# A change to a kernel

A Trainium2 kernel in raw Bass. Each change is traced through the code before it is run; then its result is given, and at the end why.

## The inputs

From the reference program:

~~~python
kernel_name = 'mk_dlrm_tower_d1_rec_r8_135d03'
~~~

The reference program's inputs, by name, type and shape:

~~~text
dense_ctx: float32 [1024, 16]
ids: int32 [1024, 50]
tbl_0: float32 [1000, 300]
tbl_1: float32 [12500, 300]
tbl_2: float32 [1000, 300]
tbl_3: float32 [1000, 300]
tbl_4: float32 [1250, 300]
tbl_5: float32 [12500, 300]
tbl_6: float32 [1250, 300]
tbl_7: float32 [1000, 300]
tbl_8: float32 [1250, 300]
tbl_9: float32 [12500, 300]
tbl_10: float32 [1000, 300]
tbl_11: float32 [12500, 300]
tbl_12: float32 [1250, 300]
tbl_13: float32 [1250, 300]
tbl_14: float32 [1250, 300]
tbl_15: float32 [1250, 300]
tbl_16: float32 [1000, 300]
tbl_17: float32 [1000, 300]
tbl_18: float32 [12500, 300]
tbl_19: float32 [1000, 300]
tbl_20: float32 [1000, 300]
tbl_21: float32 [1000, 300]
tbl_22: float32 [1250, 300]
tbl_23: float32 [1000, 300]
tbl_24: float32 [1000, 300]
tbl_25: float32 [1000, 300]
tbl_26: float32 [1250, 300]
tbl_27: float32 [1000, 300]
tbl_28: float32 [12500, 300]
tbl_29: float32 [1000, 300]
tbl_30: float32 [1000, 300]
tbl_31: float32 [1250, 300]
tbl_32: float32 [1000, 300]
tbl_33: float32 [1000, 300]
tbl_34: float32 [1000, 300]
tbl_35: float32 [1250, 300]
tbl_36: float32 [1250, 300]
tbl_37: float32 [1250, 300]
tbl_38: float32 [1000, 300]
tbl_39: float32 [1250, 300]
tbl_40: float32 [1000, 300]
tbl_41: float32 [1250, 300]
tbl_42: float32 [1250, 300]
tbl_43: float32 [1250, 300]
tbl_44: float32 [1000, 300]
tbl_45: float32 [1000, 300]
tbl_46: float32 [1250, 300]
tbl_47: float32 [1250, 300]
tbl_48: float32 [1250, 300]
tbl_49: float32 [1250, 300]
r_label_embedding: float32 [1024, 200, 300]
W_top1: float32 [216, 512]
b_top1: float32 [512]
W_top2: float32 [512, 256]
b_top2: float32 [256]
W_top3: float32 [256, 1]
L0_rec_w1: float32 [300, 8]
L0_rec_b1: float32 [8]
L0_rec_w2: float32 [8, 1]
L0_rec_w3: float32 [300, 8]
L0_rec_b3: float32 [8]
L0_rec_w4: float32 [8, 1]
L0_rec_w5: float32 [600, 300]
L0_rec_b5: float32 [300]
L0_rec_w6: float32 [300, 300]
L0_rec_b6: float32 [300]
L0_rec_w7: float32 [44850, 300]
L0_rec_b7: float32 [300]
L0_rec_w8: float32 [600, 300]
L0_rec_b8: float32 [300]
L0_rec_v: float32 [300, 4]
~~~

## The kernel

This version passes the check below. Parts that the changes do not touch are left out, as marked.

~~~python
from contextlib import ExitStack
import numpy as np
import concourse.bass as bass
from concourse import mybir
F32 = mybir.dt.float32
I32 = mybir.dt.int32
ALU = mybir.AluOpType
ACT = mybir.ActivationFunctionType
AX_X = mybir.AxisListType.X
P = 128
BATCH, FIELDS, EMB, LABELS, RANK, HIDDEN = 1024, 50, 300, 200, 4, 8
CTX, TOP1, TOP2 = 16, 512, 256
TILES = BATCH // P
PAD = float(-2 ** 32 + 1)
DISTANCES = EMB // 2
FINE = 5
COARSE = DISTANCES // FINE
THIRD = P // 3
LEFT = EMB - 2 * P - THIRD
PARTS = [(0, COARSE, 0), (3, 5, 0), (1, COARSE, 0), (2, 1, 0), (3, 5, 5)]
PART_AT = [0, 30, 35, 65, 66]
PHASE_ROWS = [P, P, COARSE * LEFT, 3 * THIRD]
UNITS = sum(n for _, n, _ in PARTS)
CHUNKS = UNITS * FINE
STAGGER = PART_AT[2]
STARTS = [UNITS * (t // 2) + STAGGER * (t % 2) for t in range(TILES)]
ENDS = [at + UNITS for at in STARTS]
TOTAL = ENDS[-1]
RING = 3
PLACES = 3
HH = 448
FG = 10
NFG = FIELDS // FG
HALF = FG
HALVES = 2 * NFG
SLAB = 8
SLABS = LABELS // SLAB
SLOTS = 3
X_SLOTS = FIELDS // SLAB
END_SLOTS = X_SLOTS + SLOTS
OUT8 = 3
DIAGS = 5
JUNK = 4
LAB_FIELDS = SLOTS * SLAB
QC, QCN = 120, 2 * EMB // 120
EC, ECN = 100, EMB // 100
ZW = LABELS + CTX
ZC, ZCN = ZW // 2, 2
M1, M2 = TOP1 // P, TOP2 // P
CONSTS = 16
FILLS = (FINE + 1) // 2
CHAIN = 8
HEAD_ABS = FG
def active(u):
    return sorted((t for t in range(TILES) if STARTS[t] <= u < ENDS[t]), key=lambda t: t % 2)
def part_of(u):
    return sum(u % UNITS >= at for at in PART_AT) - 1
def part_count(u):
    return u // UNITS * len(PARTS) + part_of(u)
def phase_of(u):
    phase, _, first = PARTS[part_of(u)]
    return phase, u % UNITS - PART_AT[part_of(u)] + first
def rows_of(u):
    return PHASE_ROWS[phase_of(u)[0]]
def begins_part(u):
    return u % UNITS in PART_AT
def slots_of(u):
    slots = [t % 2 for t in active(u)]
    return slots[0], len(slots)
def hh_at(t):
    return t % 2 * 2 + t // 2 % 2
def gathers(t):
    return 16 * FG * (t // 2 + 1)
def wsums_before(t):
    return t * 2 * FIELDS - (FIELDS if t else 0)
COST = {"dots": 39, "wsums": 46, "slab": 32, "mask": 15, "normalise": 10, "pooled": 10}
CROSS, UNIT, GATHER, LOAD_W7, LOAD_SLAB = (0, 7, 14), (0, 28, 55), 145, 20, 33
FIRST_CROSS, GATHERED = 120, -350
def pool_items(t):
    return ([("dots", t, h) for h in range(HALVES)] + [("mask", t, 0), ("normalise", t, 0)]
            + [("wsums", t, h) for h in range(HALVES)] + [("pooled", t, 0)])
def plan():
    before, items, tail = [], [[] for _ in range(TOTAL)], []
    pool_ticks, loads = {}, [(0, "w7", u) for u in range(RING)]
    pool = [item for t in range(1, TILES) for item in pool_items(t)]
    slabs = [("slab", t, s) for t in range(TILES) for s in range(SLABS)]
    now = c = npool = abs_tick = mask_at = normalise_at = 0
    begun, ended = {}, {-1: FIRST_CROSS, -2: 0, -3: 0}
    landed, weighed, slab_end, slab_ready, switch = {}, {}, [], {}, None
    gather_end = GATHERED
    for t, j in [(1, j) for j in range(NFG)] + [(2, 0), (2, 1)]:
        gather_end += 125
        landed[t, j] = gather_end + 20
    def slot_free(n):
        if switch is not None and n >= switch:
            if n < switch + X_SLOTS:
                return weighed[TILES - 1, HALVES - 1]
            return slab_end[n - END_SLOTS]
        return slab_end[n - SLOTS] if n >= SLOTS else weighed.get((1, HALVES - 1), 1e9)
    while c < TOTAL or len(slab_end) < len(slabs):
        u, nslab, due, held = c - 1, len(slab_end), 1e9, False
        if c < TOTAL:
            due = FIRST_CROSS if c < 2 else begun[c - 2] + 0.45 * UNIT[len(active(c - 2))]
            held = npool < len(pool) and c > STARTS[pool[npool][1]] - 8
            if now >= due and not held:
                now = max(now, ended[c - RING]) + CROSS[len(active(c))]
                begun[c] = max(ended[c - 1], now + 15)
                ended[c] = begun[c] + UNIT[len(active(c))]
                if c + RING < TOTAL:
                    loads.append((ended[c], "w7", c + RING))
                c += 1
                continue
        here = before if c == 0 else items[u] if c < TOTAL else tail
        item, at = None, 1e9
        if npool < len(pool):
            item = kind, t, h = pool[npool]
            at = landed.get((t, h // 2), 1e9) if kind == "dots" else 0
            if (kind == "mask" and u < mask_at or kind == "normalise" and u < normalise_at
                    or kind == "pooled" and t > 1 and u < STARTS[t - 1] - 4):
                at = due
        slab, slab_at = None, 1e9
        if nslab < len(slabs):
            slab = slabs[nslab]
            if nslab not in slab_ready and slot_free(nslab) < 1e9:
                free = slot_free(nslab)
                loads.append((free, "slab", nslab))
                slab_ready[nslab] = max(free + 45, slab_ready.get(nslab - 1, 0) + LOAD_SLAB
                                        + LOAD_W7 * (c < TOTAL))
            slab_at = slab_ready.get(nslab, 1e9)
            if c < TOTAL and u < ENDS[slab[1]] + 4:
                slab_at = max(slab_at, due)
        wanted = max(0, (u - UNITS - 4) * 172 // (TOTAL - UNITS - 7))
        urgent = False
        if item:
            left = sum(COST[kind] for kind, t, _ in pool[npool:] if t == item[1])
            urgent = held or left > (STARTS[item[1]] - 9 - u) * (UNIT[2] - CROSS[2]) * 0.8
        if item and at <= now and (urgent or nslab >= wanted or slab_at > now):
            pass
        elif slab and slab_at <= now and (nslab < wanted + 4 or c == TOTAL):
            item = slab
        elif not (item and at <= now):
            now = min(when for when in (1e9 if held else due, at, slab_at) if when > now)
            continue
        here.append(item)
        kind, t, h = item
        now += COST[kind]
        if kind == "slab":
            slab_end.append(now)
            continue
        npool += 1
        assert u <= STARTS[t] - 8, (item, u)
        if kind == "dots" and h % 2 == 0:
            for n in range(h // 2 * FG, (h // 2 + 1) * FG):
                if t > 1 or n >= HEAD_ABS:
                    abs_tick = max(abs_tick + 1, (u + 1) * FINE)
                    pool_ticks[abs_tick] = [("abs", t, n)]
        if kind == "dots" and h == HALVES - 1:
            pool_ticks.setdefault((u + 1) * FINE + 1, []).append(("exp_scores", t, 0))
            mask_at = max(u + 1, abs_tick // FINE + 1)
        if kind == "mask":
            pool_ticks.setdefault((u + 1) * FINE, []).append(("exp_softmax", t, 0))
            normalise_at = u + 2
        if kind == "wsums":
            weighed[t, h] = now
            if h % 2 and t + 1 < TILES and (t + 1, h // 2) not in landed:
                gather_end = max(gather_end, now) + GATHER
                landed[t + 1, h // 2] = gather_end + 25
        if kind == "pooled" and t == TILES - 1:
            switch = (nslab + 2 * SLOTS - 1) // SLOTS * SLOTS
    loads.sort(key=lambda load: load[0])
    return before, items, tail, pool_ticks, [load[1:] for load in loads], switch
BEFORE, ITEMS, TAIL, POOL_TICKS, LOADS, SWITCH = plan()
LABELLED = {item[1]: u for u in range(TOTAL) for item in ITEMS[u] if item[::2] == ("slab", SLABS - 1)}
ROWS_OF = {"dots": HALF, "slab": SLAB}
ROWS_BEFORE, _rows = {}, JUNK
for _item in [("dots", 0, h) for h in range(HALVES)] + BEFORE + [i for u in ITEMS for i in u] + TAIL:
    ROWS_BEFORE[_item] = _rows
    _rows += ROWS_OF.get(_item[0], 0)
def slab_slot(n):
    if n < SWITCH:
        return n % SLOTS, n // SLOTS + 1
    turn, slot = divmod(n - SWITCH + SLOTS, END_SLOTS)
    return slot, turn + (SWITCH // SLOTS if slot < SLOTS else 1)
def schedule():
    at = {}
    for u in range(1, TOTAL):
        if begins_part(u):
            first = u - (9 if phase_of(u)[0] == 2 else 5)
            for n in range(FILLS):
                at[(first + n) * FINE + 2] = ("fill", u, n)
    for t in range(TILES):
        if t:
            at[(STARTS[t] - 7) * FINE + 2] = ("qt", t, 0)
            at[(STARTS[t] - 6) * FINE + 2] = ("h", t, 0)
        if ENDS[t] < TOTAL:
            at[ENDS[t] * FINE + 4] = ("f7t", t, 0)
            at[ENDS[t] * FINE + 8] = ("out8", t, 0)
    late = []
    tops = ("zt", "h1", "h2", "y")
    for t in range(TILES):
        tick = (LABELLED.get(t, TOTAL) + 1) * FINE + 2
        taken = sorted(at)
        while any(tick - 4 < k < tick + 19 for k in taken):
            tick += 1
        if tick + 16 > TOTAL * FINE:
            late.append(t)
            continue
        for n, name in enumerate(tops):
            at[tick + 4 * n] = (name, t, 0)
    end = [("f7t", TILES - 1, 0), ("out8", TILES - 1, 0)] + [(name, t, 0) for t in late for name in tops]
    copies = {}
    for tick, (name, of, n) in sorted(at.items()):
        if name == "f7t":
            copies.setdefault(tick - 2, []).append(("f7s", of, 0))
        if name == "fill" and phase_of(of)[0] >= 2:
            copies.setdefault(tick - 2, []).append(("dup", of, n))
        copies.setdefault(tick + (2 if name == "fill" else 3), []).append((name, of, n))
    return at, end, copies
BURSTS, END_BURSTS, COPIES = schedule()
def dlrm_tower(nc, ids, tables, labels, ctx_in, w_score, b_rep, w5, b5, w6, b67_in, w7, w8, b8,
               v_i, v_j, top1, bias1, top2, bias2, top3, ident_in, y_out):
    with ExitStack() as ctx:
        def sb(name, shape, dt=F32):
            return ctx.enter_context(nc.sbuf_tensor(name, shape, dt))
        def ps(name, shape):
            return ctx.enter_context(nc.psum_tensor(name, shape, F32))
        def sem(name):
            return ctx.enter_context(nc.semaphore(name))
# ... lines 229 to 233 left out
        bias1_sb = sb("bias1_sb", [P, M1])
        top2_sb = sb("top2_sb", [P, M1, TOP2])
        bias2_sb = sb("bias2_sb", [P, M2])
        top3_sb = sb("top3_sb", [P, M2])
        pads = sb("pads", [P, FIELDS])
        g_all = sb("g_all", [P, CHUNKS])
        score_u = sb("score_u", [P, 2, EMB + 1])
        narrow = sb("narrow", [1, 3 * EMB + 2 * P])
        b5_sb = narrow[:, 0:EMB]
        bias8 = narrow[:, EMB:2 * EMB]
        b8_sb = narrow[:, 2 * EMB:3 * EMB]
        ones = narrow[:, 3 * EMB:3 * EMB + P]
        y_sb = narrow[:, 3 * EMB + P:3 * EMB + 2 * P]
        ids_sb = sb("ids_sb", [P, TILES, FIELDS], I32)
        x = sb("x", [P, FIELDS, EMB])
        absum = sb("absum", [P, FIELDS])
        columns = sb("columns", [P, 4, 2])
        top, ntop, exsum, rsum = (columns[:, i, :] for i in range(4))
        abs_junk = sb("abs_junk", [P, 2, EMB], mybir.dt.bfloat16)
        score = sb("score", [P, 2, FIELDS])
        empty = sb("empty", [P, FIELDS], I32)
        ex = sb("ex", [P, 2, FIELDS])
        qa = sb("qa", [P, 2, 2, EMB])
        q = sb("q", [P, 2 * EMB])
        hh = sb("hh", [P, 4, HH])
        fine = sb("fine", [P, PLACES, FINE, 2 * P])
        dup = sb("dup", [P, 2, 2, P])
        picked = sb("picked", [P, RING, 2, P])
        prod = sb("prod", [P, RING, FINE, 2 * P])
        w7_sb = sb("w7_sb", [P, RING, FINE * EMB])
        out8 = sb("out8", [P, OUT8, EMB])
        big = sb("big", [P, 2 * ECN * P])
        small = sb("small", [P, EMB])
        qt = big[0:QC, 0:QCN * P]
        f7t, ht = (big[0:EC, n * ECN * P:(n + 1) * ECN * P] for n in range(2))
# ... lines 269 to 275 left out
        lab_flat = lab[:].rearrange("p k e -> p (k e)")
        at = [0]
        def early(rows, *dims):
            n = int(np.prod(dims))
            at[0] += n
            view = lab_flat[0:rows, LAB_FIELDS * EMB - at[0]:LAB_FIELDS * EMB - at[0] + n]
            return view.rearrange("p (a b) -> p a b", a=dims[0]) if len(dims) == 2 else view
        score_w = early(HIDDEN, 2, EMB + 1)
        score_v = early(HIDDEN, 2, P)
# ... lines 285 to 287 left out
        junk = sb("junk", [P, JUNK, EMB])
        z = sb("z", [P, TILES, ZW])
        acc = ps("acc", [P, 3, 512])
        coarse = ps("coarse", [P, 2, 512])
# ... lines 292 to 297 left out
        ids_loaded = sem("ids_loaded")
        gathered = [[sem(f"gathered{parity}_{j}") for j in range(NFG)] for parity in range(2)]
        abs_done = sem("abs_done")
        rows_done = sem("rows_done")
        exp1_done = sem("exp1_done")
        chain = sem("chain")
        ntop_ready = sem("ntop_ready")
        exp2_done = sem("exp2_done")
        wsum_done = sem("wsum_done")
        diag_ready = sem("diag_ready")
        diag_used = sem("diag_used")
        halves_added = sem("halves_added")
        q_ready = sem("q_ready")
# ... lines 311 to 325 left out
        def row_of(t, n):
            return lab[:, n, :] if t == 1 and n < LAB_FIELDS else x[:, n, :]
        def slab_place(slot):
            if slot < SLOTS:
                return lab[:, slot * SLAB:(slot + 1) * SLAB, :]
            return x[:, (slot - SLOTS) * SLAB:(slot - SLOTS + 1) * SLAB, :]
        def hh_cols(u, start, *tail):
            tiles = active(u)
            cols = hh[:, bass.ds(hh_at(tiles[0]), 1), bass.ds(start, 1)]
            step = hh_at(tiles[-1]) - hh_at(tiles[0])
            return bass.AP(tensor=cols.tensor, offset=cols.offset,
                           ap=[list(cols.ap[0]), [max(step, 1) * HH, len(tiles)]]
                           + [list(dim) for dim in tail])
        HEAD_BURSTS = [("qt", 0, 0), ("h", 0, 0)] + [("fill", 0, n) for n in range(FILLS)]
        steps_in_order = HEAD_BURSTS + [BURSTS[tick] for tick in sorted(BURSTS)] + END_BURSTS
        Q_TURNED = {t: 3 + steps_in_order.index(("qt", t, 0)) for t in range(TILES)}
        class Steps:
            def __init__(self):
                self.pe = self.copied = self.fine = self.out8 = 0
            def copy(self, name, u, n):
                if name == "fill":
                    self.fine += 1
                elif name == "out8":
                    self.out8 += 1
                elif name == "dup":
                    self.copied += len(range(2 * n, min(2 * n + 2, FINE)))
                else:
                    self.copied += {"f7s": 1, "qt": 2, "h": 2, "f7t": 2, "zt": 1, "h1": M1, "h2": M2,
                                    "y": 1}[name]
        block = ctx.enter_context(nc.Block())
        @block.sync
        def _(sp):
# ... lines 358 to 361 left out
            for dst, src in ((ident[:], ident_in), (w5_sb[:], w5), (b5_sb, b5), (w6t, w6), (b67, b67_in),
# ... lines 363 to 366 left out
                sp.dma_start(dst, src).then_inc(consts, 16)
            for kind, n in LOADS:
                if kind == "w7":
                    if n >= RING:
                        sp.wait_ge(unit_used, n - RING + 1)
                    sp.dma_start(w7_sb[:, n % RING, :], w7[n % UNITS]).then_inc(w7_loaded[n % RING], 16)
                    continue
                slot, _ = slab_slot(n)
                t, s = divmod(n, SLABS)
                if n < SLOTS:
                    sp.wait_ge(wsum_done, wsums_before(1) + 2 * SLAB * (n + 1))
                elif SWITCH <= n < SWITCH + X_SLOTS:
                    sp.wait_ge(wsum_done, wsums_before(TILES))
                else:
                    held = n - SLOTS if n < SWITCH else n - END_SLOTS
                    sp.wait_ge(rows_done, ROWS_BEFORE["slab", held // SLABS, held % SLABS] + SLAB)
                sp.dma_start(slab_place(slot).rearrange("p k e -> p (k e)"),
                             label_rows[t, :, s * SLAB * EMB:(s + 1) * SLAB * EMB]
                             ).then_inc(slab_loaded[slot], 16)
        @block.gpsimd
        def _(pool):
            pool.dma_start(ids_sb[:], ids.rearrange("(t p) n -> p t n", p=P)).then_inc(ids_loaded, 16)
            pool.wait_ge(ids_loaded, 16)
            def gather(t, n):
                pool.indirect_dma_start(
                    out=row_of(t, n), out_offset=None, in_=tables[n],
                    in_offset=bass.IndirectOffsetOnAxis(ap=ids_sb[:, t, n:n + 1], axis=0)
                ).then_inc(gathered[t % 2][n // FG], 16)
            for n in range(FIELDS):
                gather(0, n)
            pool.wait_ge(copied, ECN + 2)
            for n in range(LAB_FIELDS):
                gather(1, n)
            for n in range(LAB_FIELDS, FIELDS):
                if n == LAB_FIELDS or n % FG == 0:
                    used = (n // FG + 1) * FG
                    pool.wait_ge(wsum_done, used)
                    pool.wait_ge(diag_used, used)
                gather(1, n)
            pool.wait_ge(wsum_done, FIELDS)
            pool.wait_ge(diag_used, FIELDS)
            for t in range(2, TILES):
                for n in range(FIELDS):
                    if t > 2 and n % FG == 0 or t == 2 and n >= LAB_FIELDS and (n == LAB_FIELDS or n % FG == 0):
                        pool.wait_ge(wsum_done, wsums_before(t - 1) + 2 * FG * (n // FG + 1))
                    gather(t, n)
            for t in (TILES - 2, TILES - 1):
                for j in range(NFG):
                    pool.wait_ge(gathered[t % 2][j], gathers(t))
        @block.vector
        def _(dve):
            dve.memset(ones, 1.0).then_inc(filled, 1)
            dve.memset(pads[:], PAD).then_inc(filled, 1)
            for r in range(JUNK):
                dve.memset(junk[:, r, :], 0.0).then_inc(rows_done, 1)
            dve.wait_ge(consts, 16 * CONSTS)
            dve.tensor_tensor(v_rows[:, 0, :], v_rows[:, 0, :], v_rows[:, 1, :],
                              ALU.mult).then_inc(g_ready, 1)
            dve.wait_ge(g_ready, 1)
            dve.tensor_reduce(g_all[:], v_rows[:, 0, :].rearrange("p (n r) -> p n r", r=RANK),
                              AX_X, ALU.add).then_inc(g_ready, 1)
            dve.wait_ge(g_ready, 2)
            dve.wait_ge(filled, 2)
            dve.wait_ge(copied, 1)
            def row(count, in0, in1, out):
                dve.wait_ge(rows_done, count - JUNK + 1)
                dve.scalar_tensor_tensor(junk[:, count % JUNK, :], in0, 1.0, in1, ALU.mult, ALU.mult,
                                         accum_out=out).then_inc(rows_done, 1)
            def dots(t, half):
                if half % 2 == 0:
                    dve.wait_ge(gathered[t % 2][half // 2], gathers(t))
                for i in range(HALF):
                    n, head = (half * HALF + i) // 2, i % 2
                    row(ROWS_BEFORE["dots", t, half] + i, row_of(t, n), score_u[:, head, 0:EMB],
                        score[:, head, n:n + 1])
            def then(t, k):
                dve.wait_ge(chain, t * CHAIN + k)
            def mask(t):
                dve.wait_ge(abs_done, FIELDS * (t + 1))
                dve.tensor_scalar(empty[:], absum[:], 0.0, None, ALU.is_equal).then_inc(chain, 1)
                dve.wait_ge(exp1_done, 2 * (t + 1))
                then(t, 1)
                dve.memset(rsum, 0.0).then_inc(chain, 1)
                for head in range(2):
                    dve.copy_predicated(score[:, head, :], empty[:], pads[:]).then_inc(chain, 1)
                then(t, 4)
                dve.tensor_reduce(top, score[:], AX_X, ALU.max).then_inc(chain, 1)
                then(t, 5)
                dve.tensor_scalar(ntop, top, -1.0, None, ALU.mult).then_inc(ntop_ready, 1)
            def normalise(t):
                dve.wait_ge(exp2_done, 2 * (t + 1))
                dve.reciprocal(rsum, exsum).then_inc(chain, 1)
                then(t, 6)
                for head in range(2):
                    dve.tensor_scalar(ex[:, head, :], ex[:, head, :], rsum[:, head:head + 1], None,
                                      ALU.mult).then_inc(chain, 1)
                then(t, 8)
            def weigh(t, k, n, head, part):
                if k < 4:
                    dve.tensor_scalar(part, row_of(t, n), ex[:, head, n:n + 1], None,
                                      ALU.mult).then_inc(wsum_done, 1)
                else:
                    dve.wait_ge(wsum_done, wsums_before(t) + k - 3)
                    dve.scalar_tensor_tensor(part, row_of(t, n), ex[:, head, n:n + 1], part,
                                             ALU.mult, ALU.add).then_inc(wsum_done, 1)
            def wsums(t, half):
                for k in range(half * HALF, (half + 1) * HALF):
                    weigh(t, k, k // 2, k % 2, qa[:, k // 2 % 2, k % 2, :])
            def pooled(t):
                dve.wait_ge(wsum_done, wsums_before(t + 1))
                dve.wait_ge(pe_step, Q_TURNED[t - 1])
                dve.tensor_tensor(q[:].rearrange("p (h e) -> p h e", h=2), qa[:, 0], qa[:, 1],
                                  ALU.add).then_inc(q_ready, 1)
                dve.wait_ge(q_ready, t + 1)
            def wsums_even():
                for k in range(FIELDS):
                    weigh(0, k, k // 2 * 2, k % 2, qa[:, k // 2 % 2, k % 2, :])
            def pooled_with():
                dve.wait_ge(wsum_done, FIELDS)
                dve.tensor_tensor(qa[:, 0], qa[:, 0], qa[:, 1], ALU.add).then_inc(halves_added, 1)
                dve.wait_ge(halves_added, 1)
                dve.wait_ge(diag_used, FIELDS)
                dve.tensor_tensor(q[:].rearrange("p (h e) -> p h e", h=2),
                                  qa[:, 0], heads[:, :, 0:EMB], ALU.add).then_inc(q_ready, 1)
                dve.wait_ge(q_ready, 1)
            def cross(u):
# ... lines 493 to 502 left out
                dve.tensor_tensor(prod[0:rows, u % RING, :, slot * P:(slot + n) * P],
                                  fine[0:rows, part_count(u) % PLACES, :, slot * P:(slot + n) * P],
                                  window, ALU.mult).then_inc(cross_ready, 1)
            def slab(t, s):
                if s == 0:
                    dve.wait_ge(out8_ready, t + 1)
                slot, loads = slab_slot(t * SLABS + s)
                dve.wait_ge(slab_loaded[slot], 16 * loads)
                for k in range(SLAB):
                    row(ROWS_BEFORE["slab", t, s] + k, slab_place(slot)[:, k, :], out8[:, t % OUT8, :],
                        z[:, t, s * SLAB + k:s * SLAB + k + 1])
            def take(items):
                for kind, t, n in items:
                    if kind == "dots":
                        dots(t, n)
                    elif kind == "mask":
                        mask(t)
                    elif kind == "normalise":
                        normalise(t)
                    elif kind == "wsums":
                        wsums(t, n)
                    elif kind == "pooled":
                        pooled(t)
                    elif kind == "slab":
                        slab(t, n)
# ... lines 528 to 539 left out
        def _(pe):
            steps = Steps()
            def done(ins):
                ins.then_inc(pe_step, 1)
                steps.pe += 1
            def after_copies():
                pe.wait_ge(copied, steps.copied)
                if steps.fine:
                    pe.wait_ge(fine_ready, steps.fine)
                if steps.out8:
                    pe.wait_ge(out8_ready, steps.out8)
            def turn_coarse(u):
                pe.wait_ge(picked_ready, u + 1)
                if u >= 2:
                    pe.wait_ge(cross_ready, u - 1)
                rows = rows_of(u)
                for t in active(u):
                    last = pe.transpose(coarse[0:rows, u % 2, t % 2 * P:(t % 2 + 1) * P],
                                        picked[:, u % RING, t % 2, 0:rows], ident[:])
                last.then_inc(coarse_ready, 1)
            def turn_fine(u, n):
                phase, _ = phase_of(u)
                rows = PHASE_ROWS[phase]
                for m in range(2 * n, min(2 * n + 2, FINE)):
                    for t in active(u):
                        dst = misc[0:rows, (m % 2 * 2 + t % 2) * P:(m % 2 * 2 + t % 2 + 1) * P]
                        if phase < 2:
                            start = (EMB, P)[phase] - m
                            last = pe.transpose(dst, hh[:, hh_at(t), start:start + P], ident[:])
                        else:
                            last = pe.transpose(dst, dup[:, m % 2, t % 2, 0:rows], ident[:])
                done(last)
            def scratch(t):
                return acc[:, t % 3, :]
            def turn_q(t):
                pe.wait_ge(q_ready, t + 1)
                for c in range(QCN):
                    dst = scratch(t)[0:QC, c * P:(c + 1) * P] if c < 4 else misc[0:QC, 0:P]
                    last = pe.transpose(dst, q[:, c * QC:(c + 1) * QC], ident[:])
                done(last)
            def make_h(t):
                dst = scratch(t)[:, 0:EMB]
                for c in range(QCN):
                    pe.matmul(dst, qt[:, c * P:(c + 1) * P], w5_sb[:, c, :], start=c == 0, stop=False)
                done(pe.matmul(dst, ones, b5_sb, start=False, stop=True))
            def turn_f7(t):
                for c in range(ECN):
                    pe.transpose(scratch(t)[0:EC, c * P:(c + 1) * P], f7s[:, c * EC:(c + 1) * EC], ident[:])
                for c in range(ECN):
                    last = pe.transpose(misc[0:EC, c * P:(c + 1) * P],
                                        hh[:, hh_at(t), c * EC:(c + 1) * EC], ident[:])
                done(last)
            def make_out8(t):
                dst = scratch(t)[:, 0:EMB]
                for c in range(ECN):
                    pe.matmul(dst, ht[:, c * P:(c + 1) * P], w68[:, c, :], start=c == 0, stop=False)
                    pe.matmul(dst, f7t[:, c * P:(c + 1) * P], w8_sb[:, c, :], start=False, stop=False)
                done(pe.matmul(dst, ones, bias8, start=False, stop=True))
            def turn_z(t):
                pe.wait_ge(rows_done, ROWS_BEFORE["slab", t, SLABS - 1] + SLAB)
                for c in range(ZCN):
                    last = pe.transpose(misc[0:ZC, c * P:(c + 1) * P], z[:, t, c * ZC:(c + 1) * ZC], ident[:])
                done(last)
            def make_h1(bank):
                for m in range(M1):
                    for c in range(ZCN):
                        last = pe.matmul(acc[:, bank, m * P:(m + 1) * P], top1_sb[:, c, m * P:(m + 1) * P],
                                         zt[:, c * P:(c + 1) * P], start=c == 0, stop=c == ZCN - 1)
                done(last)
            def make_h2():
                for m in range(M2):
                    for c in range(M1):
                        last = pe.matmul(misc[:, m * P:(m + 1) * P], top2_sb[:, c, m * P:(m + 1) * P],
                                         h1t[:, c * P:(c + 1) * P], start=c == 0, stop=c == M1 - 1)
                done(last)
            def make_y():
                for c in range(M2):
                    last = pe.matmul(misc[0:1, 0:P], top3_sb[:, c:c + 1], h2t[:, c * P:(c + 1) * P],
                                     start=c == 0, stop=c == M2 - 1)
                done(last)
# ... lines 620 to 662 left out
            for k in range(FIELDS):
                n, head = k // 2 * 2 + 1, k % 2
                pe.wait_ge(diag_ready, k + 1)
                pe.matmul(heads[:, head, 0:EMB], diag[:, k % DIAGS, :], x[:, n, :],
                          start=k < 2, stop=k >= FIELDS - 2).then_inc(diag_used, 1)
            for name, of, n in HEAD_BURSTS:
                burst(name, of, n, 0)
# ... lines 670 to 692 left out
        def _(act):
            steps = Steps()
            def turned():
                steps.pe += 1
                act.wait_ge(pe_step, steps.pe)
            def copy(out, in_, func=ACT.Copy, **kw):
                act.activation(out, in_, func, **kw).then_inc(copied, 1)
            def pick_window(u):
                phase, k = phase_of(u)
# ... lines 702 to 705 left out
                else:
                    start, windows, width = ((2 * P + THIRD, COARSE, LEFT), (2 * P, 3, THIRD))[phase - 2]
                    cols = hh_cols(u, start + windows * FINE * k + 1, [FINE, windows], [1, width])
                    out = out[:, :, 0:windows * width].rearrange("p t (k n) -> p t k n", k=windows)
                if u >= RING:
                    act.wait_ge(coarse_ready, u - RING + 1)
                act.activation(out, cols, ACT.Copy).then_inc(picked_ready, 1)
            def repeat_fine(u, n):
                phase, _ = phase_of(u)
                slot, tiles = slots_of(u)
                start, width = ((2 * P + THIRD, LEFT), (2 * P, THIRD))[phase - 2]
                times = PHASE_ROWS[phase] // width
                for m in range(2 * n, min(2 * n + 2, FINE)):
                    cols = hh_cols(u, start - m, [0, times], [1, width])
                    copy(dup[:, m % 2, slot:slot + tiles, 0:times * width].rearrange(
                        "p t (k n) -> p t k n", k=times), cols)
            def copy_fine(u, n):
                rows = rows_of(u)
                slot, tiles = slots_of(u)
                ms = range(2 * n, min(2 * n + 2, FINE))
                made = misc[0:rows, 0:len(ms) * 2 * P].rearrange("p (m b) -> p m b", b=2 * P)
                act.activation(fine[0:rows, part_count(u) % PLACES, ms[0]:ms[-1] + 1,
                                    slot * P:(slot + tiles) * P],
                               made[:, :, slot * P:(slot + tiles) * P], ACT.Copy).then_inc(fine_ready, 1)
            def respond(name, of, n, bank):
                made = steps.copied
                if name == "f7s":
                    act.wait_ge(unit_used, ENDS[of])
                    copy(f7s, acc[:, of % 3, 0:EMB])
                elif name == "dup":
                    repeat_fine(of, n)
                else:
                    turned()
                if name == "fill":
# ... lines 740 to 743 left out
                elif name == "h":
                    copy(hh[:, hh_at(of), 0:EMB], acc[:, of % 3, 0:EMB])
                    copy(hh[:, hh_at(of), EMB:HH], acc[:, of % 3, 0:HH - EMB])
                    act.wait_ge(copied, made + 2)
                elif name == "f7t":
                    copy(f7t, acc[0:EC, of % 3, 0:ECN * P])
                    copy(ht, misc[0:EC, 0:ECN * P])
                elif name == "out8":
                    if of >= OUT8:
                        act.wait_ge(rows_done, ROWS_BEFORE["slab", of - OUT8, SLABS - 1] + SLAB)
                    act.activation(out8[:, of % OUT8, :], acc[:, of % 3, 0:EMB],
                                   ACT.Copy).then_inc(out8_ready, 1)
                elif name == "zt":
# ... lines 757 to 763 left out
                        copy(h2t[:, m * P:(m + 1) * P], misc[:, m * P:(m + 1) * P], ACT.Relu,
                             bias=bias2_sb[:, m:m + 1])
                elif name == "y":
                    if of:
                        act.wait_ge(y_stored, 16 * of)
                    copy(y_sb, misc[0:1, 0:P])
                    act.wait_ge(copied, made + 1)
                    act.dma_start(y_out[of * P:(of + 1) * P, :].rearrange("b o -> o b"),
                                  y_sb).then_inc(y_stored, 16)
                steps.copy(name, of, n)
            def sum_abs(t, n):
                act.wait_ge(gathered[t % 2][n // FG], gathers(t))
                if FIELDS * t + n >= 2:
                    act.wait_ge(abs_done, FIELDS * t + n - 1)
                act.activation(abs_junk[:, n % 2, :], row_of(t, n), ACT.Abs,
                               accum_out=absum[:, n:n + 1]).then_inc(abs_done, 1)
            def exp_scores(t):
                act.wait_ge(rows_done, ROWS_BEFORE["dots", t, HALVES - 1] + HALF)
                for head in range(2):
                    act.activation(score[:, head, :], score[:, head, :], ACT.Exp,
                                   bias=score_u[:, head, EMB:EMB + 1]).then_inc(exp1_done, 1)
            def exp_softmax(t):
                act.wait_ge(ntop_ready, t + 1)
                for head in range(2):
                    act.activation(ex[:, head, :], score[:, head, :], ACT.Exp,
                                   bias=ntop[:, head:head + 1],
                                   accum_out=exsum[:, head:head + 1]).then_inc(exp2_done, 1)
            def make_diags():
                act.wait_ge(chain, CHAIN)
                for k in range(FIELDS):
                    n, head = k // 2 * 2 + 1, k % 2
                    if k >= DIAGS:
                        act.wait_ge(diag_used, k - DIAGS + 1)
                    act.activation(diag[:, k % DIAGS, :], ident[:], ACT.Copy,
                                   scale=ex[:, head, n:n + 1]).then_inc(diag_ready, 1)
            turned()
            copy(score_u[:], heads[:, :, 0:EMB + 1])
            act.wait_ge(consts, 16 * CONSTS)
            turned()
            for m in range(ECN):
                copy(w68[:, m, :], acc[0:EC, m, 0:EMB])
            copy(bias8, misc[0:1, 0:EMB])
            steps.copied += ECN + 2
            for n in range(FIELDS):
                sum_abs(0, n)
            exp_scores(0)
            exp_softmax(0)
            make_diags()
            for n in range(HEAD_ABS // 2):
                sum_abs(1, n)
            for name, of, n in HEAD_BURSTS:
                respond(name, of, n, 0)
                if name == "qt":
                    for n in range(HEAD_ABS // 2, HEAD_ABS):
                        sum_abs(1, n)
                if name == "h":
                    for u in range(RING):
                        pick_window(u)
            act.wait_ge(g_ready, 2)
            for u in range(TOTAL):
                rows = rows_of(u)
                slot, n = slots_of(u)
                act.wait_ge(cross_ready, u + 1)
                for m in range(FINE):
                    chunk = prod[0:rows, u % RING, m, slot * P:(slot + n) * P]
                    pair = u % UNITS * FINE + m
                    act.activation(chunk, chunk, ACT.Copy,
                                   scale=g_all[0:rows, pair:pair + 1]).then_inc(chunk_ready, 1)
                    if m == 1 and u + RING < TOTAL:
                        pick_window(u + RING)
                    tick = u * FINE + m
                    for name, of, i in COPIES.get(tick, ()):
                        respond(name, of, i, (max(t for t in range(TILES) if STARTS[t] <= u) + 1) % 3)
                    for name, t, i in POOL_TICKS.get(tick, ()):
                        if name == "abs":
                            sum_abs(t, i)
                        elif name == "exp_scores":
                            exp_scores(t)
                        elif name == "exp_softmax":
                            exp_softmax(t)
            respond("f7s", TILES - 1, 0, 0)
            for name, of, n in END_BURSTS:
                respond(name, of, n, TILES % 3)
            act.wait_ge(y_stored, 16 * TILES)
def pair_order():
    u, m, p = np.meshgrid(np.arange(UNITS), np.arange(FINE), np.arange(P), indexing="ij")
    phase, k0 = (np.array([phase_of(unit)[n] for unit in range(UNITS)])[u] for n in range(2))
    k = np.choose(phase, [k0, k0, p // LEFT, 3 * k0 + p // THIRD])
    d = FINE * k + m + 1
    i = (np.choose(phase, [p, P + p, 2 * P + THIRD + p % LEFT, 2 * P + p % THIRD]) - m) % EMB
    j = (i + d) % EMB
    lo, hi = np.minimum(i, j), np.maximum(i, j)
    once = (p < np.choose(phase, PHASE_ROWS)) & ~((d == DISTANCES) & (i >= DISTANCES))
    return lo, hi, once
_OUT = ((BATCH, 1), "float32")
def kernel(**inputs):
# ... lines 860 to 867 left out
    def pair_rows(idx):
        out = np.zeros((UNITS, FINE, P, RANK), np.float32)
        out[once] = a["L0_rec_v"][idx[once]]
        return out.transpose(2, 0, 1, 3).reshape(P, -1)
    def split(w, rows):
        return w.reshape(-1, rows, w.shape[-1]).transpose(1, 0, 2)
    def columns(b, rows):
        return b.reshape(-1, rows).T
# ... lines 876 to 896 left out
    for name, array in arrays.items():
        array = np.ascontiguousarray(array)
        sent[f"in_{name}"] = array
        aps[name] = nc.dram_tensor(f"in_{name}", array.shape, mybir.dt.from_np(array.dtype),
                                   kind="ExternalInput").ap()
    shape, dtype = _OUT
    y = nc.dram_tensor("out_y", shape, mybir.dt.from_np(np.dtype(dtype)), kind="ExternalOutput").ap()
# ... lines 904 to 910 left out
~~~

## The check

Each version is built for the chip and then run in the instruction-level simulator with its race detector on. The run must end, and the outputs must be finite and agree with the reference within bounds. A version can fail by a data race, a semaphore race, a deadlock, NaN or inf, wrong values, a read of memory that it has not written, or a refusal by the build. The simulator fills memory that was never written with NaN and refuses most reads of bytes that still belong to an earlier tile.

## Change 1, to the kernel above

~~~diff
--- before.py
+++ after.py
@@ -17,22 +17,22 @@
 COARSE = DISTANCES // FINE
 THIRD = P // 3
 LEFT = EMB - 2 * P - THIRD
-PARTS = [(0, COARSE, 0), (3, 5, 0), (1, COARSE, 0), (2, 1, 0), (3, 5, 5)]
-PART_AT = [0, 30, 35, 65, 66]
+PARTS = [(0, COARSE), (2, 1), (3, COARSE // 3), (1, COARSE)]
+PART_AT = [0, 30, 31, 41]
 PHASE_ROWS = [P, P, COARSE * LEFT, 3 * THIRD]
-UNITS = sum(n for _, n, _ in PARTS)
+UNITS = sum(n for _, n in PARTS)
 CHUNKS = UNITS * FINE
-STAGGER = PART_AT[2]
+STAGGER = PART_AT[3]
 STARTS = [UNITS * (t // 2) + STAGGER * (t % 2) for t in range(TILES)]
 ENDS = [at + UNITS for at in STARTS]
 TOTAL = ENDS[-1]
 RING = 3
 PLACES = 3
 HH = 448
-FG = 10
+FG = 5
 NFG = FIELDS // FG
-HALF = FG
-HALVES = 2 * NFG
+HALF = 2 * FG
+HALVES = NFG
 SLAB = 8
 SLABS = LABELS // SLAB
 SLOTS = 3
@@ -50,7 +50,7 @@
 CONSTS = 16
 FILLS = (FINE + 1) // 2
 CHAIN = 8
-HEAD_ABS = FG
+HEAD_ABS = 2 * FG
 def active(u):
     return sorted((t for t in range(TILES) if STARTS[t] <= u < ENDS[t]), key=lambda t: t % 2)
 def part_of(u):
@@ -58,8 +58,7 @@
 def part_count(u):
     return u // UNITS * len(PARTS) + part_of(u)
 def phase_of(u):
-    phase, _, first = PARTS[part_of(u)]
-    return phase, u % UNITS - PART_AT[part_of(u)] + first
+    return PARTS[part_of(u)][0], u % UNITS - PART_AT[part_of(u)]
 def rows_of(u):
     return PHASE_ROWS[phase_of(u)[0]]
 def begins_part(u):
@@ -73,23 +72,23 @@
     return 16 * FG * (t // 2 + 1)
 def wsums_before(t):
     return t * 2 * FIELDS - (FIELDS if t else 0)
-COST = {"dots": 39, "wsums": 46, "slab": 32, "mask": 15, "normalise": 10, "pooled": 10}
-CROSS, UNIT, GATHER, LOAD_W7, LOAD_SLAB = (0, 7, 14), (0, 28, 55), 145, 20, 33
-FIRST_CROSS, GATHERED = 120, -350
-def pool_items(t):
-    return ([("dots", t, h) for h in range(HALVES)] + [("mask", t, 0), ("normalise", t, 0)]
-            + [("wsums", t, h) for h in range(HALVES)] + [("pooled", t, 0)])
+COST = {"dots": 40, "wsums": 45, "slab": 32, "mask": 15, "normalise": 8, "pooled": 9}
+CROSS, UNIT, GATHER, LOAD_W7, LOAD_SLAB = (0, 8, 14), (0, 29, 57), 70, 20, 33
+FIRST_CROSS, GATHERED, FIRST_GATHER, PACE = 85, -410, 63, 75
 def plan():
     before, items, tail = [], [[] for _ in range(TOTAL)], []
     pool_ticks, loads = {}, [(0, "w7", u) for u in range(RING)]
-    pool = [item for t in range(1, TILES) for item in pool_items(t)]
+    dots = [("dots", t, h) for t in range(1, TILES) for h in range(HALVES)]
+    rest = [item for t in range(1, TILES) for item in
+            [("mask", t, 0), ("normalise", t, 0)] + [("wsums", t, h) for h in range(HALVES)] + [("pooled", t, 0)]]
     slabs = [("slab", t, s) for t in range(TILES) for s in range(SLABS)]
-    now = c = npool = abs_tick = mask_at = normalise_at = 0
+    now = c = abs_tick = normalise_at = 0
+    mask_at = {}
     begun, ended = {}, {-1: FIRST_CROSS, -2: 0, -3: 0}
     landed, weighed, slab_end, slab_ready, switch = {}, {}, [], {}, None
     gather_end = GATHERED
-    for t, j in [(1, j) for j in range(NFG)] + [(2, 0), (2, 1)]:
-        gather_end += 125
+    for t, j in [(1, j) for j in range(NFG)] + [(2, j) for j in range(LAB_FIELDS // FG)]:
+        gather_end += FIRST_GATHER
         landed[t, j] = gather_end + 20
     def slot_free(n):
         if switch is not None and n >= switch:
@@ -101,7 +100,7 @@
         u, nslab, due, held = c - 1, len(slab_end), 1e9, False
         if c < TOTAL:
             due = FIRST_CROSS if c < 2 else begun[c - 2] + 0.45 * UNIT[len(active(c - 2))]
-            held = npool < len(pool) and c > STARTS[pool[npool][1]] - 8
+            held = bool(rest) and c > STARTS[rest[0][1]] - 8
             if now >= due and not held:
                 now = max(now, ended[c - RING]) + CROSS[len(active(c))]
                 begun[c] = max(ended[c - 1], now + 15)
@@ -112,12 +111,16 @@
                 continue
         here = before if c == 0 else items[u] if c < TOTAL else tail
         item, at = None, 1e9
-        if npool < len(pool):
-            item = kind, t, h = pool[npool]
-            at = landed.get((t, h // 2), 1e9) if kind == "dots" else 0
-            if (kind == "mask" and u < mask_at or kind == "normalise" and u < normalise_at
+        if rest:
+            item, at = rest[0], 0
+            kind, t, h = item
+            if (kind == "mask" and u < mask_at.get(t, 1e9) or kind == "normalise" and u < normalise_at
                     or kind == "pooled" and t > 1 and u < STARTS[t - 1] - 4):
                 at = due
+        if dots and dots[0][1] <= rest[0][1] + 1:
+            when = landed.get(dots[0][1:], 1e9)
+            if dots[0][1] == rest[0][1] or at > now and when <= now:
+                item, at = dots[0], when
         slab, slab_at = None, 1e9
         if nslab < len(slabs):
             slab = slabs[nslab]
@@ -129,11 +132,11 @@
             slab_at = slab_ready.get(nslab, 1e9)
             if c < TOTAL and u < ENDS[slab[1]] + 4:
                 slab_at = max(slab_at, due)
-        wanted = max(0, (u - UNITS - 4) * 172 // (TOTAL - UNITS - 7))
+        wanted = max(0, (u - UNITS - 4) * PACE // 100)
         urgent = False
         if item:
-            left = sum(COST[kind] for kind, t, _ in pool[npool:] if t == item[1])
-            urgent = held or left > (STARTS[item[1]] - 9 - u) * (UNIT[2] - CROSS[2]) * 0.8
+            left = sum(COST[kind] for kind, t, _ in dots + rest if t == rest[0][1])
+            urgent = held or left > (STARTS[rest[0][1]] - 9 - u) * (UNIT[2] - CROSS[2]) * 0.8
         if item and at <= now and (urgent or nslab >= wanted or slab_at > now):
             pass
         elif slab and slab_at <= now and (nslab < wanted + 4 or c == TOTAL):
@@ -147,24 +150,26 @@
         if kind == "slab":
             slab_end.append(now)
             continue
-        npool += 1
-        assert u <= STARTS[t] - 8, (item, u)
-        if kind == "dots" and h % 2 == 0:
-            for n in range(h // 2 * FG, (h // 2 + 1) * FG):
+        if kind == "dots":
+            dots.pop(0)
+            for n in range(h * FG, (h + 1) * FG):
                 if t > 1 or n >= HEAD_ABS:
                     abs_tick = max(abs_tick + 1, (u + 1) * FINE)
                     pool_ticks[abs_tick] = [("abs", t, n)]
-        if kind == "dots" and h == HALVES - 1:
-            pool_ticks.setdefault((u + 1) * FINE + 1, []).append(("exp_scores", t, 0))
-            mask_at = max(u + 1, abs_tick // FINE + 1)
+            if h == HALVES - 1:
+                pool_ticks.setdefault((u + 1) * FINE + 1, []).append(("exp_scores", t, 0))
+                mask_at[t] = max(u + 1, abs_tick // FINE + 1)
+            continue
+        rest.pop(0)
+        assert u <= STARTS[t] - 8, (item, u)
         if kind == "mask":
             pool_ticks.setdefault((u + 1) * FINE, []).append(("exp_softmax", t, 0))
             normalise_at = u + 2
         if kind == "wsums":
             weighed[t, h] = now
-            if h % 2 and t + 1 < TILES and (t + 1, h // 2) not in landed:
+            if t + 1 < TILES and (t + 1, h) not in landed:
                 gather_end = max(gather_end, now) + GATHER
-                landed[t + 1, h // 2] = gather_end + 25
+                landed[t + 1, h] = gather_end + 25
         if kind == "pooled" and t == TILES - 1:
             switch = (nslab + 2 * SLOTS - 1) // SLOTS * SLOTS
     loads.sort(key=lambda load: load[0])
@@ -246,11 +251,11 @@
         y_sb = narrow[:, 3 * EMB + P:3 * EMB + 2 * P]
         ids_sb = sb("ids_sb", [P, TILES, FIELDS], I32)
         x = sb("x", [P, FIELDS, EMB])
-        absum = sb("absum", [P, FIELDS])
+        absum = sb("absum", [P, 2, FIELDS])
         columns = sb("columns", [P, 4, 2])
         top, ntop, exsum, rsum = (columns[:, i, :] for i in range(4))
         abs_junk = sb("abs_junk", [P, 2, EMB], mybir.dt.bfloat16)
-        score = sb("score", [P, 2, FIELDS])
+        score = sb("score", [P, 2, 2, FIELDS])
         empty = sb("empty", [P, FIELDS], I32)
         ex = sb("ex", [P, 2, FIELDS])
         qa = sb("qa", [P, 2, 2, EMB])
@@ -400,8 +405,8 @@
             for n in range(LAB_FIELDS, FIELDS):
                 if n == LAB_FIELDS or n % FG == 0:
                     used = (n // FG + 1) * FG
-                    pool.wait_ge(wsum_done, used)
-                    pool.wait_ge(diag_used, used)
+                    pool.wait_ge(wsum_done, (used + 1) // 2 * 2)
+                    pool.wait_ge(diag_used, used // 2 * 2)
                 gather(1, n)
             pool.wait_ge(wsum_done, FIELDS)
             pool.wait_ge(diag_used, FIELDS)
@@ -433,24 +438,23 @@
                 dve.scalar_tensor_tensor(junk[:, count % JUNK, :], in0, 1.0, in1, ALU.mult, ALU.mult,
                                          accum_out=out).then_inc(rows_done, 1)
             def dots(t, half):
-                if half % 2 == 0:
-                    dve.wait_ge(gathered[t % 2][half // 2], gathers(t))
+                dve.wait_ge(gathered[t % 2][half], gathers(t))
                 for i in range(HALF):
                     n, head = (half * HALF + i) // 2, i % 2
                     row(ROWS_BEFORE["dots", t, half] + i, row_of(t, n), score_u[:, head, 0:EMB],
-                        score[:, head, n:n + 1])
+                        score[:, t % 2, head, n:n + 1])
             def then(t, k):
                 dve.wait_ge(chain, t * CHAIN + k)
             def mask(t):
                 dve.wait_ge(abs_done, FIELDS * (t + 1))
-                dve.tensor_scalar(empty[:], absum[:], 0.0, None, ALU.is_equal).then_inc(chain, 1)
+                dve.tensor_scalar(empty[:], absum[:, t % 2, :], 0.0, None, ALU.is_equal).then_inc(chain, 1)
                 dve.wait_ge(exp1_done, 2 * (t + 1))
                 then(t, 1)
                 dve.memset(rsum, 0.0).then_inc(chain, 1)
                 for head in range(2):
-                    dve.copy_predicated(score[:, head, :], empty[:], pads[:]).then_inc(chain, 1)
+                    dve.copy_predicated(score[:, t % 2, head, :], empty[:], pads[:]).then_inc(chain, 1)
                 then(t, 4)
-                dve.tensor_reduce(top, score[:], AX_X, ALU.max).then_inc(chain, 1)
+                dve.tensor_reduce(top, score[:, t % 2], AX_X, ALU.max).then_inc(chain, 1)
                 then(t, 5)
                 dve.tensor_scalar(ntop, top, -1.0, None, ALU.mult).then_inc(ntop_ready, 1)
             def normalise(t):
@@ -776,16 +780,16 @@
                 if FIELDS * t + n >= 2:
                     act.wait_ge(abs_done, FIELDS * t + n - 1)
                 act.activation(abs_junk[:, n % 2, :], row_of(t, n), ACT.Abs,
-                               accum_out=absum[:, n:n + 1]).then_inc(abs_done, 1)
+                               accum_out=absum[:, t % 2, n:n + 1]).then_inc(abs_done, 1)
             def exp_scores(t):
                 act.wait_ge(rows_done, ROWS_BEFORE["dots", t, HALVES - 1] + HALF)
                 for head in range(2):
-                    act.activation(score[:, head, :], score[:, head, :], ACT.Exp,
+                    act.activation(score[:, t % 2, head, :], score[:, t % 2, head, :], ACT.Exp,
                                    bias=score_u[:, head, EMB:EMB + 1]).then_inc(exp1_done, 1)
             def exp_softmax(t):
                 act.wait_ge(ntop_ready, t + 1)
                 for head in range(2):
-                    act.activation(ex[:, head, :], score[:, head, :], ACT.Exp,
+                    act.activation(ex[:, head, :], score[:, t % 2, head, :], ACT.Exp,
                                    bias=ntop[:, head:head + 1],
                                    accum_out=exsum[:, head:head + 1]).then_inc(exp2_done, 1)
             def make_diags():
~~~

### Trace

1. The diff, hunk by hunk.
- `PARTS`, `PART_AT`, `STAGGER`: the four parts are phases 0, 2, 3, 1, and `UNITS` stays 71. The stagger goes from 35 to 41. `fine` places, `hh`, `picked` and burst ticks depend on these.
- `FG` 5, `NFG` 10, `HALF` 10, `HALVES` 10: 20 `gathered` semaphores instead of 10.
- `HEAD_ABS = 2 * FG` stays 10. `phase_of` loses its `first` offset.
- Cost constants and `plan()`: `pool` is split into `dots` and `rest`, `mask_at` becomes a dict, and `PACE` is added.
- `absum` and `score` get a parity dimension. `dots`, `mask`, `sum_abs`, `exp_scores` and `exp_softmax` index it.
- The gpsimd waits for tile 1 are rounded for an odd `used`.

2. Parts and places. The part starts are 0, 30, 31, 41, then 71, 101, 102, 112. Fills run in units 21-23 (part at 30, minus 9), 26-28 (31), 36-38 (41) and 66-68 (71). Is a `fine` place overwritten while in use? `part_count` 3 uses place 0 and is filled from unit 36, after part 0 ended at 30. Count 4 uses place 1, filled at 66, after part 1 ended at 31. Count 5 uses place 2, filled at 92, after part 2 ended at 41. `PARTS` therefore closes with `PLACES = 3`.

3. Burst ticks. `qt` and `h` for tile 1 fall in units 34 and 35. For tile 2 they fall in 64 and 65, and the fills follow at 66-68. `f7t` and `out8` of tile 0 are at ticks 359 and 363. No key of `at` is hit twice. Starts lie at 0 or 41 mod 71, both part boundaries, so `active(u)` does not change inside a part. Phase 3 gets k = 0..9 from a single part, the same values as before.

4. Gather waits for tile 1. n = 24: `used` 25, so wsum 26 and diag 24. Field 24 is weighed by k = 24, 25, giving 26. The odd fields up to 23 end with k = 23, giving 24. n = 30: `used` 35, wsum 36 (field 34, k = 35) and diag 34 (field 33, k = 33). n = 45: 50 and 50. Each row is free when overwritten. For tile 2 at n = 24 the wait is 50 + 50 = 100, which covers field 24 of tile 1.

5. Gathered counts. `gathers(1)` = 80, which is five DMAs of 16, and the waits take the full total. Tile 2 adds to parity 0 only after `wait_ge(wsum_done, FIELDS)`, past every tile 0 wait. No mixed fill shows.

6. Parity buffers. Dots of tile t+1 write `score[:, (t+1) % 2]`, last read by `exp_softmax(t-1)`. `normalise(t-1)` waited on `exp2_done` earlier on the Vector queue. `absum` of the same parity was read by `mask(t-1)`, before the `wsums` that free rows for the new gather. Each operand stays an fp32 SBUF slice. Growth is 200 + 400 bytes per partition.

7. The new `plan()` lets dots of tile t+1 be taken while `rest` still holds tile t: `if dots[0][1] == rest[0][1] or at > now and when <= now`. The activation work goes to `pool_ticks` in two ways. Softmax uses `setdefault((u + 1) * FINE, []).append(...)`, while abs uses plain assignment, `pool_ticks[abs_tick] = [("abs", t, n)]`. Can an abs assignment land on a key that already holds a softmax? For tile 1 this depends on times, since `landed[2, 0..3]` is known from the start: 303, 366, 429, 492. The plan is run by hand.

8. First trips. `landed[1, j]` = -327, -264, ..., 240. With now = 0 and c = 0, dots (1,0), (1,1), (1,2) are taken and now = 120. The last one puts abs at ticks 1-5. Crosses 0 and 1 give begun 143 and 172, ended 172 and 201, now 136. Dots (1,3) at u = 1: abs 10-14, now 176. Cross 2: now 184, begun 201, ended 230. Due for c = 3 is 172 + 13.05 = 185.05, so (1,4) at u = 2 has abs 15-19, now 224.

9. Middle trips. Cross 3: begun 247, ended 276. Cross 4: begun 276, ended 305, now 240. (1,5) at u = 4: abs 25-29, now 280. Cross 5: begun 305, ended 334, now 288, below due 289.05. (1,6): abs 30-34, now 328. Crosses 6 and 7: begun 351 and 380, now 344. (1,7) at u = 7: abs 40-44, now 384. Cross 8: begun 409, now 392 < 393.05. (1,8): abs 45-49, now 432. Crosses 9 and 10: begun 455 and 484, ended 484 and 513, now 448.

10. (1,9) at u = 10: abs 55-59, `exp_scores` appended at 56, `mask_at[1] = max(11, 12)` = 12, now 488. Cross 11: now 496, begun 513, ended 542. Due is 497.05 and u = 11 < 12, so the mask gets `at = due`. Dots (2,0) landed at 303 and are taken: abs 60-64, now 536. Cross 12: now 544, begun 559, ended 588. Due is 526.05, so cross 13 follows: now 552, u = 13, next due 559 + 13.05 = 572.05.

11. The mask of tile 1 is now ready (at = 0) and is taken at u = 13. It appends `("exp_softmax", 1, 0)` to key 14 * 5 = 70, sets `normalise_at = 15`, and now = 567. 567 < 572.05, so no cross is taken. Normalise has `u < normalise_at`, hence at = 572.05 > now, and dots (2,1), landed at 366, are taken at the same u = 13. `abs_tick = max(64 + 1, 70)` = 70, and `pool_ticks[70] = [("abs", 2, 5)]` replaces the list holding the softmax.

12. Could slabs or urgency change these trips? `slot_free(0)` is `weighed.get((1, HALVES - 1), 1e9)` = 1e9, so no slab is ready, and `wanted` is 0, so `nslab >= wanted` holds. `held` needs c > 33. The trips stand. The previous planner finished the `rest` of tile t before dots of t+1, so this key was never reassigned.

13. Consequence. ScalarE never issues `exp_softmax(1)`. Vector's `normalise(1)` executes `dve.wait_ge(exp2_done, 2 * (t + 1))` = 4, and tile 0 gave only 2. The next two increments come from `exp_softmax(2)`, behind `act.wait_ge(ntop_ready, 3)`. That value comes from `mask(2)`, which sits behind `normalise(1)` on Vector. ScalarE then stops at `cross_ready`, TensorE follows, and GpSimd waits for `wsum_done`.

14. The bodies of `burst`, `cross` and the start of `pick_window` are left out. They cannot supply `exp2_done`, as its increments stand in `exp_softmax` and ScalarE's dispatch loop is printed.

15. Weighing. The space total cannot be formed, but growth is small. Parities, places and gather counts close. The lost softmax is fixed when the program is generated, so it occurs on every schedule, and no bad value reaches an output before the stall. The forecast is a hang at `normalise(1)`.

Verdict before the run: it deadlocks (chance of passing: 3 in 100).

### Result

The version deadlocked.

~~~text
DeadlockException: Deadlock detected!
simulate(): machine quiescent with 33 timeline(s) still parked — deadlock:
  core 0 I-10522: parked on SemWait { wait: SyncWait { sync_type: semaphore, id: 143, ant_name: Some("chunk_ready"), wait_mode: sem_ge_imm, wait_value: Some(81), wait_reg: None }, receive_overhead_ns: 29 }
  core 0 I-106: parked on SemWait { wait: SyncWait { sync_type: semaphore, id: 144, ant_name: Some("unit_used"), wait_mode: sem_ge_imm, wait_value: Some(17), wait_reg: None }, receive_overhead_ns: 0 }
  core 0 I-1510: parked on SemWait { wait: SyncWait { sync_type: semaphore, id: 131, ant_name: Some("wsum_done"), wait_mode: sem_ge_imm, wait_value: Some(100), wait_reg: None }, receive_overhead_ns: 8 }
  core 0 I-17728: parked on SemWait { wait: SyncWait { sync_type: semaphore, id: 136, ant_name: Some("cross_ready"), wait_mode: sem_ge_imm, wait_value: Some(17), wait_reg: None }, receive_overhead_ns: 8 }
[cut]
~~~

## Trying a fix

Step 11 found the fault, and step 13 its stall. `cross_ready` 17 is ScalarE entering unit 16, `chunk_ready` 81 TensorE's first chunk there, `wsum_done` 100 the gather of step 4. Vector's line is probably in the cut part. The abs assignment must keep whatever its key holds.

~~~diff
--- before.py
+++ after.py
@@ -156,5 +156,5 @@
                 if t > 1 or n >= HEAD_ABS:
                     abs_tick = max(abs_tick + 1, (u + 1) * FINE)
-                    pool_ticks[abs_tick] = [("abs", t, n)]
+                    pool_ticks.setdefault(abs_tick, []).append(("abs", t, n))
             if h == HALVES - 1:
                 pool_ticks.setdefault((u + 1) * FINE + 1, []).append(("exp_scores", t, 0))
~~~

Key 70 now keeps `exp_softmax` of tile 1 ahead of the abs of field 5 of tile 2, so `exp2_done` reaches 4 and `normalise(1)` proceeds. `pool_ticks` does not feed back into the planner, so items, loads and row counts stay unchanged, and no bytes are added. That abs needs only a tile 2 gather that waits for tile 0. The remaining risk is a race or count in units after 16, which the stall hid. Chance of passing: 84 in 100.

The patched version passed the check.

The run confirms the cure in the simulator; the patched version was not run on a chip. The patch keeps both entries at the key, adds no wait beyond the one inside the restored `exp_softmax` and gives up no part of the change. The forecast's "needs only a tile 2 gather" is false: `act.wait_ge(abs_done, FIELDS * t + n - 1)` also asks for 104. Naming TensorE for the chunk wait guesses at left-out lines. The printed code shows no other place to mend.

## Why change 1 failed

The deciding rule comes from the code: a wait whose increment was never put into the program cannot end when the next increments of that semaphore sit behind the wait itself. On a chip the program would lack the instruction too, and would hang (not run).

The plain assignment also stands in the passing kernel. There one `pool` list put all of tile t before dots of tile t+1, and `normalise` came in a later unit than `mask`, so later abs ticks lay past the softmax key.

The trace in hindsight. The forecast was right, and step 11 decided it. Steps 8 to 11 recount to the same times, ticks and units. Carried on, they put `normalise(1)` after cross 15, which agrees with ScalarE parked before cross 16. The result bears out the hand-run of the plan. The pass of the patched version fits what steps 2 to 6 found for places, gather counts and parities, in the simulator only. Step 14 set aside the left-out bodies and did not rest on them.

To carry over. When a schedule generator is changed so that two kinds of work can interleave, check every write to a shared per-tick table for plain assignment over a key that may already hold an entry, and run the plan by hand to the first possible collision.
